# Differential attention with a soft mixture-of-experts branch, added to the input

A Trainium2 kernel in raw Bass, and a series of changes to it. Each change is traced through the code, then its result is given.

The kernel runs three phases, `setup_phase`, `main_phase` and `combine_phase`, each in its own `nc.Block()` with explicit semaphores between the engines. The setup builds the identity and mask, normalises `x`, transposes it and the router weights into `xT` and `phiT`, and splits operands into high and low parts. The main loop walks 128 attention steps `v`, three PSUM banks of `ps_s` per step: the tensor engine writes scores, `bank_max` on the Vector engine adds the mask and finds row maxima, `softmax_exp` on the Scalar engine takes exponentials in `e0` and `e1`, and Pool normalises them. Router logits, dispatch weights and combine weights for 32 token tiles run in the same loop, with combine weights spilled to `c_dram`. The last phase reloads those weights into `c_back`, mixes the expert outputs, and adds the attention result and `x`.

## The inputs

The reference program's inputs, by name, type and shape:

~~~text
L0_attn_x: float32 [16, 256, 128]
L0_attn_Wq: float32 [128, 2048]
L0_attn_Wk: float32 [128, 2048]
L0_attn_Wv: float32 [128, 2048]
L0_attn_Wo: float32 [1024, 128]
L0_attn_lq1: float32 [64]
L0_attn_lk1: float32 [64]
L0_attn_lq2: float32 [64]
L0_attn_lk2: float32 [64]
L0_ffn_phi_w: float32 [2048, 128]
L0_ffn_phi_b: float32 [2048]
L0_ffn_expert_w: float32 [64, 128, 128]
L0_ffn_expert_b: float32 [64, 128]
~~~

## The kernel

This version passes the check below. Parts that the changes do not touch are left out, as marked.

~~~python
from contextlib import ExitStack
import numpy as np
import concourse.bass as bass
from concourse import mybir
from concourse.alu_op_type import AluOpType as ALU
F32 = mybir.dt.float32
F32R = mybir.dt.float32r
BF16 = mybir.dt.bfloat16
ACT = mybir.ActivationFunctionType
AX = mybir.AxisListType
P = 128
NB, S, D = 16, 256, 128
NT = NB * S
NTT = NT // P
DH = 64
NH = 16
NHH = 2 * NH
G = 4
NG = NHH // G
GV = G * DH
NPAIR = NB // 2
PT = 2 * S
NU = NG * NPAIR
NV = 2 * NU
NE, NP_, NS_ = 64, 32, 2048
NST = NS_ // P
BK = 512
EB = BK // NP_
LAMBDA_INIT = 0.8
OUT_SCALE = 1.0 - LAMBDA_INIT
SCORE_SCALE = DH ** -0.5
EPS = 1e-5
MASKED = -1e30
HIGHEST = 3e38
ITER = NTT
EW = NE // 8
def wait(eng, sem, value):
    if value > 0:
        eng.wait_ge(sem, value)
def live(i, n):
    return 0 <= i < n
def f32(ap):
    return ap.bitcast(F32)
def product3(pe, out, w_hi, w_lo, m_hi, m_lo, start=True, stop=True):
    pe.matmul(out, w_hi, m_hi, start=start, stop=False, skip_group_check=True)
    pe.matmul(out, w_hi, m_lo, start=False, stop=False, skip_group_check=True)
    return pe.matmul(out, w_lo, m_hi, start=False, stop=stop, skip_group_check=True)
def group_view(w, g):
    return w.rearrange("p (s k r e d) -> k e p s r d", s=2, r=2, e=2, d=DH)[g // 2, g % 2]
# ... lines 50 to 71 left out
def values_high(nc, act, env, g):
    act.wait_ge(env["v_raw_in"], 16 * (g + 1))
    for scale, src, dst in value_halves(env):
        nc.scalar.activation(dst[0], src, ACT.Identity, scale=scale).then_inc(env["v_hi"], 1)
def values_low(nc, dve, env, g):
    for n, (scale, src, dst) in enumerate(value_halves(env)):
# ... lines 78 to 83 left out
def output_low(nc, dve, env, g):
    dve.wait_ge(env["wo_hi"], g + 1)
    nc.vector.tensor_tensor(env["wo_w"][1][:], env["wo_raw"][:], f32(env["wo_w"][0][:]), ALU.subtract
                            ).then_inc(env["wo_lo"], 1)
def setup_phase(nc, env):
    NBANK = 6
    with ExitStack() as ctx:
        def sb(name, shape, dt=F32):
            return ctx.enter_context(nc.sbuf_tensor(name, shape, dt))
        def sem(name):
            return ctx.enter_context(nc.semaphore(name))
# ... lines 95 to 107 left out
        ps = ctx.enter_context(nc.psum_tensor("ps_setup", [P, NBANK, BK], F32))
        x_loaded = [sem(f"x_loaded{c}") for c in range(4)]
        loaded = {n: sem("loaded_" + n) for n in ("phi", "l")}
        s_const = sem("s_const")
        job_done = sem("job_done")
        hi_out = sem("hi_out")
        lo_out = sem("lo_out")
        ln_step = sem("ln_step")
        var_root = sem("var_root")
        xn_dve, xn_act = sem("xn_dve"), sem("xn_act")
        lam_step = sem("lam_step")
        lam_exp = sem("lam_exp")
        ident, mask = env["ident"], env["mask"]
        xT, phiT, x_sb, neg_lam = env["xT"], env["phiT"], env["xn"], env["neg_lam"]
        x_tiles = env["x"].rearrange("(t p) d -> p t d", p=P)
        QT = NTT // 4
        N_DVE = 5
        jobs = [("phi", i) for i in range(4)] + [("x", i) for i in range(8)]
        def parts(kind, i):
            return [t[:, i * BK:(i + 1) * BK] for t in (phiT if kind == "phi" else xT)]
        block = ctx.enter_context(nc.Block())
        @block.sync
        def _(sp):
            for c in (0, 2):
                sp.dma_start(x_sb[:, c * QT:(c + 1) * QT, :], x_tiles[:, c * QT:(c + 1) * QT, :]
                             ).then_inc(x_loaded[c], 16)
            for i, v in enumerate(("lq1", "lk1", "lq2", "lk2")):
                sp.dma_start(lqk[:, i, :], env[v].partition_broadcast(P)).then_inc(loaded["l"], 16)
            sp.dma_start(phi_w[:], env["phi_w"].rearrange("(t p) d -> p t d", p=P)).then_inc(loaded["phi"], 16)
            load_output(sp, env, 0)
            sp.dma_start(env["bias"][:], env["phi_b"].partition_broadcast(P)).then_inc(env["bias_in"], 16)
            for q in range(2):
                sp.wait_ge(hi_out, 4 + q + 1)
                sp.wait_ge(lo_out, 4 + q + 1)
                for h in range(2):
                    sp.dma_start(f32(env["xs"][q][h][:]), f32(xT[h][:, q * PT:(q + 1) * PT])
                                 ).then_inc(env["xs_in"][q], 16)
                if q == 0:
                    for h in range(2):
                        sp.dma_start(f32(env["fx"][h][:]), f32(xT[h][:, 0:P])).then_inc(env["fx_in"], 16)
        @block.gpsimd
        def _(pool):
            nc.gpsimd.memset(ident[:], 0.0).then_inc(s_const, 1)
            nc.gpsimd.memset(mask[:], 0.0).then_inc(s_const, 1)
            pool.wait_ge(s_const, 2)
            nc.gpsimd.affine_select(out=ident[:], in_=ident[:], compare_op=ALU.not_equal, fill=1.0, base=0,
                                    pattern=[[-1, P]], channel_multiplier=1).then_inc(s_const, 1)
            nc.gpsimd.affine_select(out=mask[:, P:S], in_=mask[:, P:S], compare_op=ALU.is_ge, fill=MASKED, base=0,
                                    pattern=[[-1, P]], channel_multiplier=1).then_inc(s_const, 1)
            nc.gpsimd.memset(env["o_acc"][:], 0.0)
            nc.gpsimd.memset(env["xt_acc"][:], 0.0)
        @block.scalar
        def _(act):
            for c in (1, 3):
                act.dma_start(x_sb[:, c * QT:(c + 1) * QT, :], x_tiles[:, c * QT:(c + 1) * QT, :]
                              ).then_inc(x_loaded[c], 16)
            load_projections(act, env, 0)
            load_values(act, env, 0)
            def take_hi(n):
                act.wait_ge(job_done, n + 1)
                nc.scalar.activation(parts(*jobs[n])[0], ps[:, n % NBANK, :], ACT.Copy).then_inc(hi_out, 1)
            act.wait_ge(ln_step, 1)
            nc.scalar.activation(root[:], var[:], ACT.Sqrt).then_inc(var_root, 1)
            act.wait_ge(lam_step, 2)
            nc.scalar.activation(lexp[:], ldot[:], ACT.Exp).then_inc(lam_exp, 1)
            for n in range(4):
                take_hi(n)
            projections_high(nc, act, env, 0)
            act.wait_ge(ln_step, 7)
            for t in range(4 * N_DVE, NTT):
                ins = nc.scalar.activation(x_sb[:, t, :], x_sb[:, t, :], ACT.Identity, bias=shift[:, t:t + 1],
                                           scale=rstd[:, t:t + 1])
                if t % 4 == 3:
                    ins.then_inc(xn_act, 1)
            for n in range(4, len(jobs)):
                take_hi(n)
            act.wait_ge(lam_step, 4)
            values_high(nc, act, env, 0)
            output_high(nc, act, env, 0)
        @block.vector
        def _(dve):
# ... lines 189 to 197 left out
            dve.drain()
            nc.vector.tensor_scalar(var[:], mv[:, :, 1], EPS, None, ALU.add).then_inc(ln_step, 1)
            dve.wait_ge(loaded["l"], 64)
            nc.vector.tensor_tensor(lprod[:], lqk[:, 0:4:2, :], lqk[:, 1:4:2, :], ALU.mult).then_inc(lam_step, 1)
            dve.wait_ge(lam_step, 1)
            nc.vector.tensor_reduce(ldot[:], lprod[:], AX.X, ALU.add).then_inc(lam_step, 1)
            dve.wait_ge(var_root, 1)
            nc.vector.reciprocal(quot[:], root[:]).then_inc(ln_step, 1)
            dve.wait_ge(ln_step, 2)
            nc.vector.tensor_tensor(quot[:], quot[:], var[:], ALU.mult).then_inc(ln_step, 1)
            dve.wait_ge(ln_step, 3)
            nc.vector.tensor_tensor(quot[:], quot[:], root[:], ALU.add).then_inc(ln_step, 1)
            dve.wait_ge(ln_step, 4)
            nc.vector.tensor_scalar(quot[:], quot[:], 0.5, None, ALU.mult).then_inc(ln_step, 1)
# ... lines 212 to 216 left out
            for t in range(4 * N_DVE):
                ins = nc.vector.tensor_scalar(x_sb[:, t, :], x_sb[:, t, :], mv[:, t, 0:1], rstd[:, t:t + 1],
                                              ALU.subtract, ALU.mult)
                if t % 4 == 3:
                    ins.then_inc(xn_dve, 1)
            def take_lo(n):
                hi, lo = parts(*jobs[n])
# ... lines 224 to 229 left out
            nc.vector.tensor_tensor(lam[:], lexp[:, 0:1], lexp[:, 1:2], ALU.subtract).then_inc(lam_step, 1)
            dve.wait_ge(lam_step, 3)
            nc.vector.tensor_scalar(neg_lam[:], lam[:], LAMBDA_INIT, -OUT_SCALE, ALU.add, ALU.mult).then_inc(lam_step, 1)
            for n in range(4, len(jobs)):
                take_lo(n)
            values_low(nc, dve, env, 0)
            output_low(nc, dve, env, 0)
        @block.tensor
        def _(pe):
            pe.wait_ge(s_const, 4)
            for n, (kind, i) in enumerate(jobs):
                if n >= NBANK:
                    pe.wait_ge(hi_out, n - NBANK + 1)
                    pe.wait_ge(lo_out, n - NBANK + 1)
                if kind == "phi" and i == 0:
                    pe.wait_ge(loaded["phi"], 16)
                if kind == "x":
                    if i < N_DVE:
                        pe.wait_ge(xn_dve, i + 1)
                    else:
                        pe.wait_ge(xn_act, i - N_DVE + 1)
                for j in range(4):
                    src = phi_w if kind == "phi" else x_sb
                    mm = pe.transpose(ps[:, n % NBANK, j * P:(j + 1) * P], src[:, 4 * i + j, :], ident[:])
                mm.then_inc(job_done, 1)
def main_phase(nc, env):
    with ExitStack() as ctx:
        def sb(name, shape, dt=F32):
            return ctx.enter_context(nc.sbuf_tensor(name, shape, dt))
        def psum(name, banks):
            return ctx.enter_context(nc.psum_tensor(name, [P, banks, BK], F32))
        def sem(name):
            return ctx.enter_context(nc.semaphore(name))
# ... lines 263 to 300 left out
        NQ = NST // 4
        NDVE = NST // 2
        LAST = NTT - 1
        BANKS = (dict(v0=0, v1=1, wo=0, lg=1, xt=0),
# ... lines 305 to 308 left out
        SB = (1, 2, 0)
        def xt_bank(t, j):
            return j % 2 if t == LAST else BANKS[j]["xt"]
        def slot_of(i):
            return 2 * (i % 2) + i // 2
        def bank_of(buf, t, j):
            return buf[:, (t % 2) * NS_ + j * BK:(t % 2) * NS_ + (j + 1) * BK]
        def by_expert(ap):
            return ap.rearrange("p (e s) -> p e s", s=NP_)
        def back(it, j, n):
            return it + (j - n) // 4, (j - n) % 4
        ident, mask = env["ident"], env["mask"]
        xT, phiT, o_acc, xt_acc = env["xT"], env["phiT"], env["o_acc"], env["xt_acc"]
        m_all, c_all = env["m_all"], env["c_all"]
        x_sb, xs, a_w, v_w, wo_w = env["xn"], env["xs"], env["a_w"], env["v_w"], env["wo_w"]
        fx, bias, c_dram = env["fx"], env["bias"], env["c_dram"]
        PER = NPAIR // 2
        block = ctx.enter_context(nc.Block())
        def run(step):
            for it in range(ITER + 2):
                for j in range(4):
                    step(it, j, it // PER, it % PER)
        @block.sync
        def _(sp):
# ... lines 333 to 338 left out
            def load_tile(it):
                if live(it, NTT):
                    wait(sp, xt_mm, 4 * it)
                    wait(sp, lg_mm, 4 * (it + 1))
                if live(it + 1, NTT):
                    for h in range(2):
                        sp.dma_start(f32(fx[h][:]), f32(xT[h][:, (it + 1) * P:(it + 2) * P])).then_inc(fx_in, 16)
                if live(it, NTT):
                    sp.dma_start(fxn[:], x_sb[:, it, :]
                                 ).then_inc(fxn_in, 16)
            def store_weights(t, j):
                if live(t, NTT):
                    sp.wait_ge(c_exp, 4 * t + j + 1)
                    sp.dma_start(c_dram[t, j], bank_of(logit, t, j)).then_inc(c_stored[t % 2][j], 16)
            def iteration(it, kk, g):
                load_xs(2 * it + 2, 0, (2 * kk + 2) % NPAIR)
# ... lines 355 to 371 left out
            for q in range(2):
                sp.wait_ge(xs_in[q], 16 * NU)
            sp.wait_ge(fx_in, 32 * NTT)
            def load_experts(c):
# ... lines 376 to 380 left out
                load_weights(sp, env, n)
            iteration(ITER - 1, (ITER - 1) % PER, (ITER - 1) // PER)
            sp.wait_ge(fxn_in, 16 * NTT)
            load_experts(7)
            sp.wait_ge(xt_mm, 4 * LAST)
            per_tile = env["expert_b"].rearrange("(t r) h -> r t h", r=4)
            for r in range(4):
                sp.dma_start(env["eb"][NP_ * r:NP_ * (r + 1)], per_tile[r].partition_broadcast(NP_)
                             ).then_inc(env["eb_in"], 16)
            for n in range(4 * NTT - 6, 4 * NTT):
                store_weights(n // 4, n % 4)
            for r in range(2):
                for j in range(4):
                    sp.wait_ge(c_stored[r][j], 16 * (NTT // 2))
        @block.tensor
        def _(pe):
            last_use = {}
            def take_bank(b, by, count):
                if b in last_use:
                    wait(pe, *last_use[b])
                last_use[b] = (by, count)
# ... lines 402 to 413 left out
                    else:
                        src = e1[q][:, slot_of(2 * k + i // 2), 0:P]
                    mm = pe.transpose(bank[:, i * P:(i + 1) * P], src, ident[:])
                mm.then_inc(t_mm, 1)
            def scores(v, j, unit):
                b, q = j % 2, (j // 2) % 2
                if b == 0:
                    pe.wait_ge(qk_dve, 2 * (unit + 1))
                    pe.wait_ge(qk_act, 2 * (unit + 1))
                def head(i, tile):
                    rows, c0 = slice((i % 2) * DH, (i % 2 + 1) * DH), b * S
                    queries = qk[q][rows, i // 2, c0 + tile * P:c0 + (tile + 1) * P]
                    keys = qk[q][rows, 2 + i // 2, c0:c0 + (tile + 1) * P]
                    if tile == 0:
                        out = ps_s[:, 0, i * P:(i + 1) * P]
                    else:
                        out = ps_s[:, 1 + i % 2, (i // 2) * S:(i // 2 + 1) * S]
                    return pe.matmul(out, queries, keys, start=(i, tile) in ((0, 1), (1, 0), (1, 1)), stop=True,
                                     skip_group_check=True)
                def free(k):
                    wait(pe, max_done, 2 * G * (v - 1) + (2, 4, 8)[SB.index(k)])
                free(1)
                head(0, 1)
                free(0)
                head(1, 0)
                head(3, 0).then_inc(odd_half, 1)
                head(2, 1).then_inc(s_mm[1], 1)
                free(2)
                head(1, 1)
                head(3, 1).then_inc(s_mm[2], 1)
                pe.wait_ge(odd_half, v + 1)
                head(0, 0)
                head(2, 0).then_inc(s_mm[0], 1)
            def logits(t, j):
                pe.wait_ge(fx_in, 32 * (t + 1))
                out = take_bank(BANKS[j]["lg"], lg_out, 4 * t + j + 1)
                product3(pe, out, fx[0][:], fx[1][:], phiT[0][:, j * BK:(j + 1) * BK],
                         phiT[1][:, j * BK:(j + 1) * BK]).then_inc(lg_mm, 1)
            def dispatch(t, j):
                if j == 0:
                    pe.wait_ge(fxn_in, 16 * (t + 1))
                pe.wait_ge(d_norm, 4 * t + j + 1)
                out = take_bank(xt_bank(t, j), xt_out, 4 * t + j + 1)
                pe.matmul(out, fxn[:], bank_of(disp, t, j), start=True, stop=True).then_inc(xt_mm, 1)
            def output(v, j, unit):
                b, q = j % 2, (j // 2) % 2
# ... lines 460 to 483 left out
            def make_v(unit, q, g, half, b):
# ... lines 485 to 491 left out
                mm.then_inc(v_mm, 1)
            def times_wo(unit, g, b):
                pe.wait_ge(env["wo_hi"], g + 1)
                pe.wait_ge(env["wo_lo"], g + 1)
                pe.wait_ge(o_hi, unit + 1)
                pe.wait_ge(o_lo, unit + 1)
                out = take_bank(b, wo_out, unit + 1)
                product3(pe, out, wo_w[0][:], wo_w[1][:], o_t[0][:], o_t[1][:]).then_inc(wo_mm, 1)
            def step(it, j, g, kk):
# ... lines 501 to 528 left out
                    scores(v, j, unit)
                if v == NV + 1:
                    dispatch(LAST, 1)
                if live(v - 2, NV):
                    output(v - 2, (j + 2) % 4, unit - 1)
                if live(it, NTT):
                    logits(it, j)
                if live(it - 1, NTT) and v != NV + 1:
                    dispatch(it - 1, j)
                if v == NV + 3:
                    times_wo(NU - 1, NG - 1, BANKS[2]["wo"])
            for i in range(G):
                project(0, 0, 0, i, i % 2)
            run(step)
            for c in range(NQ):
                pe.wait_ge(clip_done, c + 1)
                for t in range(4 * c, 4 * c + 4):
                    mm = pe.transpose(free_banks[c][:, (t % 4) * P:(t % 4 + 1) * P], xt_acc[:, t * P:(t + 1) * P],
                                      ident[:])
                mm.then_inc(xs_mm, 1)
# ... lines 549 to 565 left out
        def _(act):
            def transposed_out(v, q, k):
                if live(v, NV):
                    act.wait_ge(t_mm, 3 * v + k + 1)
                    wait(act, av_mm, v)
                    nc.scalar.activation(pT[:, k, :], ps_t[:, (q + k) % 2, :], ACT.Copy).then_inc(t_out, 1)
            def softmax_exp(v, j):
                q = j % 2
                wait(act, t_mm, 3 * (v - 1))
                wait(act, inv_done, v - 1)
                done = 2 * G * v
                for n, k in enumerate(SB):
                    for i in range(G if k == 0 else 2):
                        done += 1
                        act.wait_ge(max_done, done)
                        h = i if k == 0 else 2 * (k - 1) + i
                        c = h if k == 0 else G + h
                        dst = e0[q][:, h, :] if k == 0 else e1[q][:, h, :]
                        ins = nc.scalar.activation(dst, dst, ACT.Exp,
                                                   bias=neg_max[:, q, c:c + 1], scale=-1.0, accum_out=total[:, q, c:c + 1])
                    ins.then_inc(exp_done, 1)
            def take_v(unit, j, half):
                if live(unit, NU):
                    act.wait_ge(v_mm, 2 * unit + half + 1)
                    wait(act, av_mm, 2 * (unit - 1))
                    nc.scalar.activation(v_sb[(j // 2) % 2][:, 2 * half:2 * half + 2, :],
                                         ps_tu[:, BANKS[j][f"v{half}"], :].rearrange("p (t n) -> p t n", t=2),
                                         ACT.Copy).then_inc(v_out, 1)
            def take_keys(unit, q, i, b):
                act.wait_ge(qk_mm, G * unit + i + 1)
                nc.scalar.activation(qk[q][:, i, :], ps_tu[:, b, :], ACT.Copy).then_inc(qk_act, 1)
            def step(it, j, g, kk):
# ... lines 598 to 616 left out
                if live(t, NTT):
                    act.wait_ge(c_sub, 4 * t + jj + 1)
                    bank = bank_of(logit, t, jj)
                    nc.scalar.activation(bank, bank, ACT.Exp).then_inc(c_exp, 1)
                t, jj = back(it, j, 1)
                if live(t, NTT):
                    act.wait_ge(d_sub, 4 * t + jj + 1)
                    bank = bank_of(disp, t, jj)
                    nc.scalar.activation(bank, bank, ACT.Exp).then_inc(d_exp, 1)
                if live(v, NV):
                    softmax_exp(v, j)
# ... lines 628 to 645 left out
            for c in range(NQ):
                part = xslot[:, 4 * c:4 * c + 4, :]
                if 4 * c < NDVE:
                    act.wait_ge(xhat, c + 1)
                    nc.scalar.activation(part, part, ACT.Tanh).then_inc(th, 1)
                else:
                    for t in range(4 * c, 4 * c + 4):
                        ins = nc.scalar.activation(xslot[:, t, :], xslot[:, t, :], ACT.Tanh, bias=shift[:, t:t + 1],
                                                   scale=rstd[:, t:t + 1])
                    ins.then_inc(th, 1)
            for c in range(NQ):
                act.wait_ge(xh_mm, c + 1)
                nc.scalar.activation(xhT[:, c * BK:(c + 1) * BK], free_banks[c], ACT.Copy).then_inc(xh_out, 1)
            for c in range(NQ):
                act.wait_ge(y_out, c + 1)
                part = slice(4 * c, 4 * c + 4)
                nc.scalar.activation(env["y_t"][0][:, part, :], env["eb"][:, part, :], ACT.Copy).then_inc(y_hi, 1)
        @block.vector
        def _(dve):
            def bank_max(v, j):
                q = j % 2
                for n, k in enumerate(SB):
                    dve.wait_ge(s_mm[k], v + 1)
                    if n == 0:
                        wait(dve, exp_done, 3 * (v - 1))
                    heads, width, here = (G, P, mask[:, P:S]) if k == 0 else (2, S, mask[:])
                    c = 0 if k == 0 else G + 2 * (k - 1)
                    for i in range(heads):
                        part = ps_s[:, k, i * width:(i + 1) * width]
                        dst = e0[q][:, i, :] if k == 0 else e1[q][:, 2 * (k - 1) + i, :]
                        nc.vector.tensor_tensor_reduce(out=dst, in0=part, in1=here, scale=-1.0, scalar=HIGHEST,
                                                       op0=ALU.add, op1=ALU.min, accum_out=neg_max[:, q, c + i:c + i + 1]
                                                       ).then_inc(max_done, 1)
            def take_queries(unit, q, i, b):
                dve.wait_ge(qk_mm, G * unit + i + 1)
                nc.vector.tensor_scalar(qk[q][:, i, :], ps_tu[:, b, :], SCORE_SCALE, None, ALU.mult
                                        ).then_inc(qk_dve, 1)
            def next_queries(it, j, i):
                unit = 2 * it + j // 2 + 1
                if live(unit, NU):
                    take_queries(unit, (j // 2 + 1) % 2, i, BANKS[j][f"p{i}"])
            def take_slots(t, j):
                if live(t, NTT):
                    dve.wait_ge(xt_mm, 4 * t + j + 1)
                    wait(dve, xt_out, 4 * (t - 1) + j + 1)
                    acc = xt_acc[:, j * BK:(j + 1) * BK]
                    nc.vector.tensor_tensor(acc, ps_tu[:, xt_bank(t, j), :], acc, ALU.add).then_inc(xt_out, 1)
            def inverse(v, q):
                if live(v, NV):
                    dve.wait_ge(exp_done, 3 * v + 3)
                    wait(dve, norm_done, v - 1)
                    nc.vector.reciprocal(inv[:, q, :], total[:, q, :]).then_inc(inv_done, 1)
            def take_logits(t, j):
                if t == 0 and j == 0:
                    dve.wait_ge(bias_in, 16)
                dve.wait_ge(lg_mm, 4 * t + j + 1)
                if t >= 2:
                    dve.wait_ge(c_bank, 3 * (t - 2) + max(j, 1))
                    dve.wait_ge(c_stored[t % 2][j], 16 * (t // 2))
                nc.vector.tensor_tensor(bank_of(logit, t, j), ps_tu[:, BANKS[j]["lg"], :],
                                        bias[:, j * BK:(j + 1) * BK], ALU.add).then_inc(lg_out, 1)
            def group_max(t, j):
                n = 4 * t + j
                dve.wait_ge(lg_out, n + 1)
                wait(dve, d_sub, n - 3)
                nc.vector.tensor_reduce(gmax[:, j, :], by_expert(bank_of(logit, t, j)), AX.X,
                                        ALU.max).then_inc(g_done, 1)
            def slot_max(t, j):
                if live(t, NTT) and j > 0:
                    wait(dve, m_bank, 3 * t + j - 1)
                    wait(dve, m_done, t)
                    before = bank_of(logit, t, 0) if j == 1 else m_run[:]
                    nc.vector.tensor_tensor(m_run[:], before, bank_of(logit, t, j), ALU.max).then_inc(m_bank, 1)
            def slot_max_end(t):
                if live(t, NTT):
                    dve.wait_ge(m_bank, 3 * (t + 1))
                    wait(dve, m_done, t)
                    nc.vector.tensor_reduce(m_all[:, t % 2 * NP_:(t % 2 + 1) * NP_],
                                            m_run[:].rearrange("p (e s) -> p s e", s=NP_), AX.X,
                                            ALU.max).then_inc(m_done, 1)
            def dispatch_sum(t, j):
                if live(t, NTT):
                    dve.wait_ge(d_exp, 4 * t + j + 1)
                    nc.vector.tensor_reduce(dsum[:, j, :], by_expert(bank_of(disp, t, j)), AX.X,
                                            ALU.add).then_inc(d_sum, 1)
            def dispatch_inverse(t, j):
                if live(t, NTT):
# ... lines 733 to 736 left out
            def slot_sum(t):
                if live(t, NTT):
                    dve.wait_ge(c_bank, 3 * (t + 1))
                    wait(dve, c_sum, t)
                    nc.vector.tensor_reduce(c_all[:, t * NP_:(t + 1) * NP_],
                                            by_expert(c_run[:]).rearrange("p e s -> p s e"), AX.X,
                                            ALU.add).then_inc(c_sum, 1)
            def slot_inverse(t):
                if live(t, NTT):
                    dve.wait_ge(c_sum, t + 1)
                    part = c_all[:, t * NP_:(t + 1) * NP_]
                    nc.vector.reciprocal(part, part).then_inc(c_inv, 1)
            def take_wo(unit, b):
                dve.wait_ge(wo_mm, unit + 1)
                wait(dve, wo_out, unit)
                o = o_acc[:, (unit % NPAIR) * PT:(unit % NPAIR + 1) * PT]
                nc.vector.tensor_tensor(o, ps_tu[:, b, :], o, ALU.add).then_inc(wo_out, 1)
            def step(it, j, g, kk):
                v = 4 * it + j
# ... lines 756 to 797 left out
            for c in range(NQ):
                dve.wait_ge(xt_out, 4 * LAST + c + 1)
                part = xt_acc[:, c * BK:(c + 1) * BK]
                nc.vector.tensor_scalar(part, part, -33000.0, 65000.0, ALU.max, ALU.min).then_inc(clip_done, 1)
            for t in range(NST):
                if t % 4 == 0:
# ... lines 804 to 808 left out
            dve.drain()
            nc.vector.tensor_scalar(var[:], mv[:, :, 1], EPS, None, ALU.add).then_inc(ln2, 1)
            dve.wait_ge(root_done, 1)
            nc.vector.reciprocal(quot[:], root[:]).then_inc(ln2, 1)
            dve.wait_ge(ln2, 2)
            nc.vector.tensor_tensor(quot[:], quot[:], var[:], ALU.mult).then_inc(ln2, 1)
            dve.wait_ge(ln2, 3)
            nc.vector.tensor_tensor(quot[:], quot[:], root[:], ALU.add).then_inc(ln2, 1)
            dve.wait_ge(ln2, 4)
            nc.vector.tensor_scalar(quot[:], quot[:], 0.5, None, ALU.mult).then_inc(ln2, 1)
# ... lines 819 to 823 left out
            for t in range(NDVE):
                ins = nc.vector.tensor_scalar(xslot[:, t, :], xslot[:, t, :], mv[:, t, 0:1], rstd[:, t:t + 1],
                                              ALU.subtract, ALU.mult)
                if t % 4 == 3:
                    ins.then_inc(xhat, 1)
            for j in range(1, 4):
                dve.wait_ge(c_exp, 4 * LAST + j + 1)
                wait(dve, c_bank, 3 * LAST + j - 1)
                so_far = bank_of(logit, LAST, 0) if j == 1 else c_run[:]
                nc.vector.tensor_tensor(c_run[:], so_far, bank_of(logit, LAST, j), ALU.add).then_inc(c_bank, 1)
            slot_sum(LAST)
            dve.wait_ge(env["eb_in"], 64)
            eb, y_t = env["eb"], env["y_t"]
            for c in range(NQ + 1):
                if c < NQ:
                    dve.wait_ge(y_mm, c + 1)
                    part = slice(4 * c, 4 * c + 4)
                    nc.vector.tensor_tensor(eb[:, part, :], free_banks[c].rearrange("p (t h) -> p t h", t=4),
                                            eb[:, part, :], ALU.add).then_inc(y_out, 1)
                if c > 0:
                    dve.wait_ge(y_hi, c)
# ... lines 845 to 847 left out
        @block.gpsimd
        def _(pool):
            def step(it, j, g, kk):
                v = 4 * it + j
                t, jj = back(it, j, 1)
                if live(t, NTT):
                    pool.wait_ge(g_done, 4 * t + jj + 1)
                    wait(pool, xt_mm, 4 * (t - 2) + jj + 1)
                    nc.gpsimd.tensor_tensor(by_expert(bank_of(disp, t, jj)), by_expert(bank_of(logit, t, jj)),
                                            gmax[:, jj, :].unsqueeze(2).to_broadcast([P, EB, NP_]),
                                            ALU.subtract).then_inc(d_sub, 1)
                if live(v - 1, NV):
                    q = (j + 1) % 2
                    pool.wait_ge(inv_done, v)
                    nc.gpsimd.tensor_tensor(e0[q][:], e0[q][:], inv[:, q, 0:G].unsqueeze(2)
                                            .to_broadcast([P, G, P]), ALU.mult)
                    nc.gpsimd.tensor_tensor(e1[q][:], e1[q][:], inv[:, q, G:2 * G].unsqueeze(2)
                                            .to_broadcast([P, G, S]), ALU.mult).then_inc(norm_done, 1)
                def add_banks():
                    t, jj = back(it, j, 7)
                    if live(t, LAST) and jj > 0:
                        pool.wait_ge(c_exp, 4 * t + jj + 1)
                        wait(pool, c_bank, 3 * t + jj - 1)
                        wait(pool, c_sum, t)
                        so_far = bank_of(logit, t, 0) if jj == 1 else c_run[:]
                        nc.gpsimd.tensor_tensor(c_run[:], so_far, bank_of(logit, t, jj), ALU.add).then_inc(c_bank, 1)
                if it < ITER:
                    add_banks()
                t, jj = back(it, j, 2)
                if live(t, NTT):
                    pool.wait_ge(d_inv, 4 * t + jj + 1)
                    bank = by_expert(bank_of(disp, t, jj))
                    nc.gpsimd.tensor_tensor(bank, bank, dinv[:, jj, :].unsqueeze(2).to_broadcast([P, EB, NP_]),
                                            ALU.mult).then_inc(d_norm, 1)
                if it >= ITER:
                    add_banks()
                t, jj = back(it, j, 5)
                if live(t, NTT):
                    pool.wait_ge(m_done, t + 1)
                    bank = by_expert(bank_of(logit, t, jj))
                    nc.gpsimd.tensor_tensor(bank, bank, m_all[:, t % 2 * NP_:(t % 2 + 1) * NP_].unsqueeze(1)
                                            .to_broadcast([P, EB, NP_]), ALU.subtract).then_inc(c_sub, 1)
            run(step)
            for c in range(2):
                pool.wait_ge(env["c_back_in"][c], 16)
                for i in range(4):
                    ins = normalise(nc.gpsimd, env, c, i)
                ins.then_inc(env["by_pool"], 1)
def expert_weights(env, first, count):
    place, at = env["ew"][first // EW]
    at += (first % EW) * D
    return place[:, at:at + count * D].rearrange("p (n d) -> p n d", d=D)
def normalise(eng, env, c, i):
    part = env["c_back"][c % len(env["c_back"])][:, i, :].rearrange("p (e s) -> p e s", s=NP_)
    t = 4 * (c // 4) + i
    return eng.tensor_tensor(part, part, env["c_all"][:, t * NP_:(t + 1) * NP_].unsqueeze(1)
                             .to_broadcast([P, EB, NP_]), ALU.mult)
def load_weights(eng, env, n):
    p, j = divmod(n, 4)
    q = n % len(env["c_back"])
    eng.dma_start(env["c_back"][q], env["c_dram"][4 * p:4 * p + 4, j].rearrange("t p n -> p t n")
                  ).then_inc(env["c_back_in"][q], 16)
def combine_phase(nc, env):
    with ExitStack() as ctx:
        def sb(name, shape, dt=F32):
            return ctx.enter_context(nc.sbuf_tensor(name, shape, dt))
        def psum(name, banks):
            return ctx.enter_context(nc.psum_tensor(name, [P, banks, BK], F32))
        def sem(name):
            return ctx.enter_context(nc.semaphore(name))
        RL = 5
        R = 6
        LAG = 4
        NC = NST * NPAIR
# ... lines 922 to 933 left out
        NB_ = len(c_back)
        x_pair = env["x"].rearrange("(n t p) d -> n p t d", p=P, t=4)
        out_pair = env["out"].rearrange("(n t p) d -> n p t d", p=P, t=4)
        NG_ = 4 * NPAIR
        def shares(c):
            return 2 <= c < NG_ and c % 4 > 0
        def shared(c):
            return sum(shares(k) for k in range(c))
        block = ctx.enter_context(nc.Block())
        @block.sync
        def _(sp):
            def exchange(p):
                if p < NPAIR:
                    wait(sp, res_done, p - 1)
                    sp.dma_start(xres[:, p % 2], x_pair[p]).then_inc(x_in[p % 2], 16)
                if p > 0:
                    sp.wait_ge(res_done, p)
                    sp.dma_start(out_pair[p - 1], res[:, (p - 1) % 2]).then_inc(stored[(p - 1) % 2], 16)
            for n in range(2, NB_):
                load_weights(sp, env, n)
            for n in range(NB_, 4 * NPAIR + NB_):
                if n < 4 * NPAIR:
                    sp.wait_ge(ct_mm, 4 * (n - NB_ + 1))
                    load_weights(sp, env, n)
                if (n - NB_) % 4 == 2:
                    exchange((n - NB_) // 4)
            exchange(NPAIR)
            for q in range(2):
                sp.wait_ge(stored[q], 16 * NPAIR // 2)
        @block.gpsimd
        def _(pool):
            for c in range(2, NG_):
                pool.wait_ge(c_back_in[c % NB_], 16 * (c // NB_ + 1))
                for i in range(3 if shares(c) else 4):
                    ins = normalise(nc.gpsimd, env, c, i)
                ins.then_inc(by_pool, 1)
        @block.tensor
        def _(pe):
            def untranspose(p):
                pe.wait_ge(fin_done, p + 1)
                wait(pe, res_done, p)
                for i in range(4):
                    mm = pe.transpose(ps_f[:, 0, i * P:(i + 1) * P], fin[:, i * P:(i + 1) * P], ident[:])
                mm.then_inc(f_mm, 1)
            def turn(n):
                c, st = divmod(n, 4)
                if st == 0:
                    pe.wait_ge(by_pool, c + 1)
                    wait(pe, by_dve, shared(c + 1))
                wait(pe, c_low, n - RL + 1)
                for i in range(4):
                    mm = pe.transpose(ps_c[:, n % RL, i * P:(i + 1) * P], c_back[c % NB_][:, i, st * P:(st + 1) * P],
                                      ident[:])
                mm.then_inc(ct_mm, 1)
            def mix(n):
                p, st = divmod(n, NST)
                pe.wait_ge(c_low, n + 1)
                if st == 0:
                    wait(pe, fin_done, p - 1)
                product3(pe, ps_y[:, p % 2, :], y_t[0][:, st, :], y_t[1][:, st, :], c_hi[:, n % R, :],
                         c_lo[:, n % R, :], start=(st == 0), stop=(st == NST - 1)).then_inc(y_mm, 1)
            for n in range(NC + LAG):
                if n < NC:
                    turn(n)
                if n >= LAG:
                    mix(n - LAG)
                if n % NST == 8 and n > NST:
                    untranspose(n // NST - 1)
            untranspose(NPAIR - 1)
        @block.scalar
        def _(act):
            for n in range(NC):
                act.wait_ge(ct_mm, n + 1)
                wait(act, y_mm, n - R + 1)
                nc.scalar.activation(c_hi[:, n % R, :], ps_c[:, n % RL, :], ACT.Copy).then_inc(c_high, 1)
        @block.vector
        def _(dve):
            def add_x(p):
                dve.wait_ge(f_mm, p + 1)
                dve.wait_ge(x_in[p % 2], 16 * (p // 2 + 1))
                wait(dve, stored[p % 2], 16 * (p // 2))
                nc.vector.tensor_tensor(res[:, p % 2], ps_f[:, 0, :].rearrange("p (t d) -> p t d", t=4),
                                        xres[:, p % 2], ALU.add).then_inc(res_done, 1)
            def finish(p):
                dve.wait_ge(y_mm, NST * (p + 1))
                wait(dve, f_mm, p)
                nc.vector.tensor_tensor(fin[:], ps_y[:, p % 2, :], o_acc[:, p * PT:(p + 1) * PT],
                                        ALU.add).then_inc(fin_done, 1)
            for n in range(NC):
                p, st = divmod(n, NST)
                c = n // 4 + 1
                if n % 4 == 0 and shares(c):
                    dve.wait_ge(c_back_in[c % NB_], 16 * (c // NB_ + 1))
                    normalise(nc.vector, env, c, 3).then_inc(by_dve, 1)
                dve.wait_ge(c_high, n + 1)
                wait(dve, y_mm, n - R + 1)
                nc.vector.tensor_tensor(c_lo[:, n % R, :], ps_c[:, n % RL, :], f32(c_hi[:, n % R, :]),
                                        ALU.subtract).then_inc(c_low, 1)
                if st == LAG + 2 and p > 0:
                    finish(p - 1)
                if st == 11 and p > 0:
                    add_x(p - 1)
            finish(NPAIR - 1)
            add_x(NPAIR - 1)
def shared_buffers(nc, ctx, env):
    def sb(name, shape, dt=F32):
        return ctx.enter_context(nc.sbuf_tensor(name, shape, dt))
    env["xs"] = [[sb(f"xs{q}{h}", [P, PT], F32R) for h in range(2)] for q in range(2)]
    env["a_raw"] = sb("a_raw", [P, G * P])
    env["v_raw"] = sb("v_raw", [P, GV])
    env["wo_raw"] = sb("wo_raw", [P, D])
    env["a_w"] = [sb(f"a_w{h}", [P, G * P], F32R) for h in range(2)]
    env["v_w"] = [sb(f"v_w{h}", [P, GV], F32R) for h in range(2)]
    env["wo_w"] = [sb(f"wo_w{h}", [P, D], F32R) for h in range(2)]
    env["fx"] = [sb(f"fx{h}", [P, P], F32R) for h in range(2)]
    env["bias"] = sb("bias", [P, NS_])
    env["neg_lam"] = sb("neg_lam", [P, 1])
    env["mask"] = sb("mask", [P, S], BF16)
    env["m_all"] = sb("m_all", [P, 2 * NP_])
def build(nc, x, wq, wk, wv, wo, lq1, lk1, lq2, lk2, phi_w, phi_b, expert_w, expert_b, out):
    with ExitStack() as ctx:
        def sb(name, shape, dt=F32):
            return ctx.enter_context(nc.sbuf_tensor(name, shape, dt))
        env = dict(x=x.rearrange("b s d -> (b s) d"), wq=wq, wk=wk, wv=wv, wo=wo, lq1=lq1, lk1=lk1, lq2=lq2, lk2=lk2,
                   phi_w=phi_w, phi_b=phi_b, expert_w=expert_w, expert_b=expert_b,
                   out=out.rearrange("b s d -> (b s) d"))
        def sem(name):
            return ctx.enter_context(nc.semaphore(name))
        for name in ("a_raw_in", "v_raw_in", "wo_raw_in", "a_hi", "a_lo", "v_hi", "v_lo", "wo_hi", "wo_lo", "fx_in",
                     "bias_in"):
            env[name] = sem(name)
        env["xs_in"] = [sem("xs_in0"), sem("xs_in1")]
        env["c_dram"] = nc.dram_tensor("c_scratch", [NTT, 4, P, BK], F32, kind="Internal").ap()
        env["ident"] = sb("ident", [P, P])
        xn = env["xn"] = sb("xn", [P, NTT, D])
        xT = env["xT"] = [sb(f"xT{h}", [P, NT], F32R) for h in range(2)]
        phiT = env["phiT"] = [sb(f"phiT{h}", [P, NS_], F32R) for h in range(2)]
        logit = env["logit"] = sb("logit", [P, 2 * NS_])
        disp = env["disp"] = sb("disp", [P, 2 * NS_])
        env["o_acc"] = sb("o_acc", [P, NT])
        env["xt_acc"] = sb("xt_acc", [P, NS_])
        env["c_all"] = sb("c_all", [P, NTT * NP_])
        for name in ("ew_in", "eb_in", "by_pool"):
            env[name] = sem(name)
        env["c_back_in"] = [sem(f"c_back_in{q}") for q in range(4)]
        span = EW * D
        rows = xn[:].rearrange("p t d -> p (t d)")
        env["ew"] = [(f32(xT[h][:]), n * span) for h in range(2) for n in range(2)] + [(rows, n * span) for n in range(4)]
        env["eb"] = disp[:, 0:NS_].rearrange("p (t d) -> p t d", d=D)
        env["y_t"] = [phiT[h][:].rearrange("p (t d) -> p t d", d=D) for h in range(2)]
        env["c_back"] = [f32(xT[h][:, NT // 2:NT]).rearrange("p (t n) -> p t n", t=4) for h in range(2)]
        with ExitStack() as inner:
            shared_buffers(nc, inner, env)
            setup_phase(nc, env)
            main_phase(nc, env)
        env["c_back"] += [sb(f"c_back{q}", [P, 4, BK])[:] for q in range(2, 4)]
        combine_phase(nc, env)
_INS = ["L0_attn_x", "L0_attn_Wq", "L0_attn_Wk", "L0_attn_Wv", "L0_attn_Wo", "L0_attn_lq1", "L0_attn_lk1",
        "L0_attn_lq2", "L0_attn_lk2", "L0_ffn_phi_w", "L0_ffn_phi_b", "L0_ffn_expert_w", "L0_ffn_expert_b"]
def kernel(**inputs):
# ... lines 1094 to 1097 left out
    for name in _INS:
        a = np.ascontiguousarray(inputs[name])
        arrays[f"in_{name}"] = a
        args.append(nc.dram_tensor(f"in_{name}", a.shape, mybir.dt.from_np(a.dtype), kind="ExternalInput").ap())
    out = nc.dram_tensor("out_dram", (NB, S, D), F32, kind="ExternalOutput").ap()
# ... lines 1103 to 1106 left out
~~~

## The check

Each version is built for the chip and then run in the instruction-level simulator with its race detector on. The run must end, and the outputs must be finite and agree with the reference within bounds. A version can fail by a data race (a PSUM bank conflict among them), a semaphore race, a deadlock, NaN or inf, wrong values, a read of memory that it has not written, or a refusal by the build. The simulator fills memory that was never written with NaN and refuses most reads of bytes that still belong to an earlier tile.

## Change 1, to the kernel above

~~~diff
--- before.py
+++ after.py
@@ -117,7 +117,7 @@
         xn_dve, xn_act = sem("xn_dve"), sem("xn_act")
         lam_step = sem("lam_step")
         lam_exp = sem("lam_exp")
-        ident, mask = env["ident"], env["mask"]
+        ident, identb, mask = env["ident"], env["identb"], env["mask"]
         xT, phiT, x_sb, neg_lam = env["xT"], env["phiT"], env["xn"], env["neg_lam"]
         x_tiles = env["x"].rearrange("(t p) d -> p t d", p=P)
         QT = NTT // 4
@@ -147,11 +147,13 @@
                         sp.dma_start(f32(env["fx"][h][:]), f32(xT[h][:, 0:P])).then_inc(env["fx_in"], 16)
         @block.gpsimd
         def _(pool):
-            nc.gpsimd.memset(ident[:], 0.0).then_inc(s_const, 1)
+            for t in (ident, identb):
+                nc.gpsimd.memset(t[:], 0.0).then_inc(s_const, 1)
             nc.gpsimd.memset(mask[:], 0.0).then_inc(s_const, 1)
-            pool.wait_ge(s_const, 2)
-            nc.gpsimd.affine_select(out=ident[:], in_=ident[:], compare_op=ALU.not_equal, fill=1.0, base=0,
-                                    pattern=[[-1, P]], channel_multiplier=1).then_inc(s_const, 1)
+            pool.wait_ge(s_const, 3)
+            for t in (ident, identb):
+                nc.gpsimd.affine_select(out=t[:], in_=t[:], compare_op=ALU.not_equal, fill=1.0, base=0,
+                                        pattern=[[-1, P]], channel_multiplier=1).then_inc(s_const, 1)
             nc.gpsimd.affine_select(out=mask[:, P:S], in_=mask[:, P:S], compare_op=ALU.is_ge, fill=MASKED, base=0,
                                     pattern=[[-1, P]], channel_multiplier=1).then_inc(s_const, 1)
             nc.gpsimd.memset(env["o_acc"][:], 0.0)
@@ -236,7 +238,7 @@
             output_low(nc, dve, env, 0)
         @block.tensor
         def _(pe):
-            pe.wait_ge(s_const, 4)
+            pe.wait_ge(s_const, 6)
             for n, (kind, i) in enumerate(jobs):
                 if n >= NBANK:
                     pe.wait_ge(hi_out, n - NBANK + 1)
@@ -317,7 +319,7 @@
             return ap.rearrange("p (e s) -> p e s", s=NP_)
         def back(it, j, n):
             return it + (j - n) // 4, (j - n) % 4
-        ident, mask = env["ident"], env["mask"]
+        ident, identb, mask = env["ident"], env["identb"], env["mask"]
         xT, phiT, o_acc, xt_acc = env["xT"], env["phiT"], env["o_acc"], env["xt_acc"]
         m_all, c_all = env["m_all"], env["c_all"]
         x_sb, xs, a_w, v_w, wo_w = env["xn"], env["xs"], env["a_w"], env["v_w"], env["wo_w"]
@@ -1048,6 +1050,7 @@
     env["fx"] = [sb(f"fx{h}", [P, P], F32R) for h in range(2)]
     env["bias"] = sb("bias", [P, NS_])
     env["neg_lam"] = sb("neg_lam", [P, 1])
+    env["identb"] = sb("identb", [P, P], BF16)
     env["mask"] = sb("mask", [P, S], BF16)
     env["m_all"] = sb("m_all", [P, 2 * NP_])
 def build(nc, x, wq, wk, wv, wo, lq1, lk1, lq2, lk2, phi_w, phi_b, expert_w, expert_b, out):
~~~

The change adds a BF16 identity buffer `identb`, built on the Pool queue beside `ident`, and raises the waits on `s_const` to 3 and 6. Two things are to be checked: whether the increments of `s_const` make 3 mean that all three memsets are done and 6 that all three selects are done, and whether `identb` is allocated before `setup_phase` and `main_phase` look it up and fits in SBUF.

Three memsets, on `ident`, `identb` and `mask`, each add one to `s_const`. The selects that also add to it stand behind `pool.wait_ge(s_const, 3)` on the same queue, so only the memsets can bring the count to 3, and at 3 all of them are done. The three selects then add one each. That makes 3 + 3 = 6, so `pe.wait_ge(s_const, 6)` is reached, and only when every select, the one on `ident` included, has completed.

`shared_buffers` creates `env["identb"]`, and `build` calls it before `setup_phase` and `main_phase`, so both lookups find the key. A `[P, P]` BF16 tensor takes 256 bytes per partition. The other buffers that `build` and `shared_buffers` hold through these phases sum to 156,420 bytes. The main loop's operands `qk`, `e0`, `e1`, `pT`, `v_sb`, `o_t`, `fxn`, `m_run`, `c_run`, `gmax`, `dsum` and `dinv` come to 52,480 at four bytes an element. With `identb` the sum is 209,156 of about 212,992 usable bytes, which leaves 3,836 for small buffers such as `neg_max`, `total` and `inv`, 64 bytes each.

Verdict: it passes the check.

Result: the version passed the check.

## Change 2, on top of change 1

This one passes the check and is taken as given; some later changes start from it.

~~~diff
--- before.py
+++ after.py
@@ -433,7 +433,7 @@
                     return pe.matmul(out, queries, keys, start=(i, tile) in ((0, 1), (1, 0), (1, 1)), stop=True,
                                      skip_group_check=True)
                 def free(k):
-                    wait(pe, max_done, 2 * G * (v - 1) + (2, 4, 8)[SB.index(k)])
+                    wait(pe, exp_done, 3 * (v - 1) + SB.index(k) + 1)
                 free(1)
                 head(0, 1)
                 free(0)
~~~

## Change 3, on top of change 2

~~~diff
--- before.py
+++ after.py
@@ -577,13 +577,14 @@
                 wait(act, inv_done, v - 1)
                 done = 2 * G * v
                 for n, k in enumerate(SB):
-                    for i in range(G if k == 0 else 2):
+                    heads, width = (G, P) if k == 0 else (2, S)
+                    for i in range(heads):
                         done += 1
                         act.wait_ge(max_done, done)
                         h = i if k == 0 else 2 * (k - 1) + i
                         c = h if k == 0 else G + h
                         dst = e0[q][:, h, :] if k == 0 else e1[q][:, h, :]
-                        ins = nc.scalar.activation(dst, dst, ACT.Exp,
+                        ins = nc.scalar.activation(dst, ps_s[:, k, i * width:(i + 1) * width], ACT.Exp,
                                                    bias=neg_max[:, q, c:c + 1], scale=-1.0, accum_out=total[:, q, c:c + 1])
                     ins.then_inc(exp_done, 1)
             def take_v(unit, j, half):
@@ -674,8 +675,7 @@
                     c = 0 if k == 0 else G + 2 * (k - 1)
                     for i in range(heads):
                         part = ps_s[:, k, i * width:(i + 1) * width]
-                        dst = e0[q][:, i, :] if k == 0 else e1[q][:, 2 * (k - 1) + i, :]
-                        nc.vector.tensor_tensor_reduce(out=dst, in0=part, in1=here, scale=-1.0, scalar=HIGHEST,
+                        nc.vector.tensor_tensor_reduce(out=part, in0=part, in1=here, scale=-1.0, scalar=HIGHEST,
                                                        op0=ALU.add, op1=ALU.min, accum_out=neg_max[:, q, c + i:c + i + 1]
                                                        ).then_inc(max_done, 1)
             def take_queries(unit, q, i, b):
~~~

The change makes `bank_max` write its negated, masked scores back into `ps_s`, and makes `softmax_exp` read them there instead of from `e0` and `e1`. Two things are to be checked: whether the Scalar engine's reads of a `ps_s` bank are kept apart from `bank_max`'s accesses to other heads of that bank, and whether `free(k)` holds the next scores back until those reads are done.

`bank_max` takes bank 1 first, with two `tensor_tensor_reduce` instructions, on `ps_s` columns 0 to 255 and 256 to 511 of that bank. Each adds one to `max_done`. In step 0 `softmax_exp` waits for `max_done` at 1, and its first activation now reads columns 0 to 255 from `ps_s`. At 1 only the first reduction is known to be complete. The second reads and, with `out=part`, writes the other half of the same 2 KiB bank, on all 128 partitions. Nothing orders it with the activation.

By the Trainium skill, "PSUM — Partial Sum Buffer", two engines on one bank and quadrant collide even at disjoint columns, and the colliding read can return wrong data.

`free(k)` waits for `exp_done` at `3 * (v - 1) + SB.index(k) + 1`, raised by the last activation of bank `k`. The Scalar queue is in order, so its reads of that bank are done and the next scores are held back. That place holds; the first bank of step 0 is already a data race between Vector and Scalar.

Verdict: it fails with a data race.

Result: the version failed with a data race.

~~~text
PsumBankConflict: PSUM bank conflict (core 0): Activation READ(ps_s) and the earlier DVE WRITE(ps_s) both use PSUM bank 3, partitions 0-31, and nothing orders them: the earlier instruction is DVE instruction #116 and engine Activation is only synchronized with DVE instructions through #115. Two engines may not access one 2048-byte PSUM bank within the same 32-partition quadrant at the same time, reads included and whether or not their bytes overlap (here partitions 0-127 on DVE and 0-127 on Activation): the bank is one single-ported RAM per partition and the hardware does not arbitrate. On trn2 the NEFF runs to completion and NRT reports TRAINIUM_NC_ERROR_TYPE_PSUM_COLLISION (NRT_EXEC_COMPLETED_WITH_ERR, code 1004), a colliding read can return corrupted data and a colliding Activation or DVE write is mostly dropped; measured for every pairing of a PE write, an Activation read or write and a DVE read or write in one block, clean across quadrants and across banks. Order the two with a semaphore wait, or put them on different banks. (neuron-cc's scheduler fences such pairs, in a pass concourse does not run; Tile serializes the accesses to each PSUM bank.)
[cut]
~~~

## Change 4, to the kernel above

~~~diff
--- before.py
+++ after.py
@@ -387,8 +387,16 @@
             for r in range(4):
                 sp.dma_start(env["eb"][NP_ * r:NP_ * (r + 1)], per_tile[r].partition_broadcast(NP_)
                              ).then_inc(env["eb_in"], 16)
-            for n in range(4 * NTT - 6, 4 * NTT):
+            sp.wait_ge(xt_mm, 4 * NTT)
+            load_weights(sp, env, 2)
+            for n in range(4 * NTT - 6, 4 * LAST):
                 store_weights(n // 4, n % 4)
+            for j in range(4):
+                sp.wait_ge(c_stored[0][j], 16 * (NTT // 2))
+            sp.wait_ge(c_bank, 3 * LAST)
+            load_weights(sp, env, 3)
+            for j in range(4):
+                store_weights(LAST, j)
             for r in range(2):
                 for j in range(4):
                     sp.wait_ge(c_stored[r][j], 16 * (NTT // 2))
@@ -535,8 +543,6 @@
                     logits(it, j)
                 if live(it - 1, NTT) and v != NV + 1:
                     dispatch(it - 1, j)
-                if v == NV + 3:
-                    times_wo(NU - 1, NG - 1, BANKS[2]["wo"])
             for i in range(G):
                 project(0, 0, 0, i, i % 2)
             run(step)
~~~

The change issues `load_weights` for 2 and 3 within `main_phase`, reorders the last `store_weights` calls around them, and removes the `times_wo` call at `v == NV + 3`. Two things are to be checked: whether `wo_mm` still reaches every count that `take_wo` waits for, unit `NU - 1` included, and whether the `c_back` buffer each load selects is free, with `c_back_in` counts matching their waiters.

`NU` is 8 * 8 = 64, and `take_wo` for unit 63 waits for `wo_mm` at 64, one count per `times_wo`. The deleted line called `times_wo(NU - 1, ...)`, so that wait is left one short and would stall the Vector queue. `dispatch(it - 1, j)` for the last tile stands ahead of the deleted call in the step, so `xt_mm` still reaches 4 * 32 = 128.

The sync queue then passes `sp.wait_ge(xt_mm, 4 * NTT)` and issues load 2. `build` lengthens `env["c_back"]` only after `main_phase`, so its length is 2, `q` is 2 % 2 = 0, and the DMA writes `c_back[0]`, the upper half of `xT[0]`. Pool's `normalise` multiplies chunk 0 in place there once `c_back_in[0]` reaches 16.

Those products follow Pool's `run(step)`. On Pool, `xt_mm` at 128 rests on `d_norm`, raised inside `run(step)`, so it does not cover them. Two writes to the same bytes of `xT[0]` are unordered: a data race. Neither the load nor those products wait on `wo_mm`, so the missing count does not keep the race from being met.

Verdict: it fails with a data race.

Result: the version failed with a data race.

~~~text
RaceCondition: Single-core race (core 0)
WRITE(xT0) without proper synchronization with prior op WRITE(xT0) which is Pool instruction #746, but this WRITE is only synchronized with Pool instructions through #739. The current op is SDMA packets on HWDGE queue of SP (qSPDynamicHW) engines 0,1,2,3,4,5,6,7,8,9,10,11,12,13,14,15 (#405 on engine 0).
Prior Instruction I-21578 :  PL TensorTensor wait:S[c_back_in0]>=16 out=[dt.float32@xT0_set+2048:[[4096, 128], [1, 512]]] in=[dt.float32@xT0_set+2048:[[4096, 128], [1, 512]], dt.float32@c_all_set:[[1024, 128], [0, 16], [1, 32]]] op=AluOpType.mult 
[cut]
~~~

## Change 5, on top of change 2

~~~diff
--- before.py
+++ after.py
@@ -31,7 +31,6 @@
 SCORE_SCALE = DH ** -0.5
 EPS = 1e-5
 MASKED = -1e30
-HIGHEST = 3e38
 ITER = NTT
 EW = NE // 8
 def wait(eng, sem, value):
@@ -154,8 +153,8 @@
             for t in (ident, identb):
                 nc.gpsimd.affine_select(out=t[:], in_=t[:], compare_op=ALU.not_equal, fill=1.0, base=0,
                                         pattern=[[-1, P]], channel_multiplier=1).then_inc(s_const, 1)
-            nc.gpsimd.affine_select(out=mask[:, P:S], in_=mask[:, P:S], compare_op=ALU.is_ge, fill=MASKED, base=0,
-                                    pattern=[[-1, P]], channel_multiplier=1).then_inc(s_const, 1)
+            nc.gpsimd.affine_select(out=mask[:], in_=mask[:], compare_op=ALU.is_ge, fill=MASKED, base=0,
+                                    pattern=[[0, G], [-1, P]], channel_multiplier=1).then_inc(s_const, 1)
             nc.gpsimd.memset(env["o_acc"][:], 0.0)
             nc.gpsimd.memset(env["xt_acc"][:], 0.0)
         @block.scalar
@@ -422,6 +421,13 @@
                 if b == 0:
                     pe.wait_ge(qk_dve, 2 * (unit + 1))
                     pe.wait_ge(qk_act, 2 * (unit + 1))
+                for n, k in enumerate(SB):
+                    wait(pe, exp_done, 3 * (v - 1) + n + 1)
+                    heads = G if k == 0 else 2
+                    masked = ps_s[:, k, :].rearrange("p (h t) -> p h t", h=heads)
+                    if k > 0:
+                        masked = masked[:, :, P:S]
+                    pe.matmul(masked, identb[:], mask[:, 0:heads, :], start=True, stop=False, skip_group_check=True)
                 def head(i, tile):
                     rows, c0 = slice((i % 2) * DH, (i % 2 + 1) * DH), b * S
                     queries = qk[q][rows, i // 2, c0 + tile * P:c0 + (tile + 1) * P]
@@ -430,17 +436,11 @@
                         out = ps_s[:, 0, i * P:(i + 1) * P]
                     else:
                         out = ps_s[:, 1 + i % 2, (i // 2) * S:(i // 2 + 1) * S]
-                    return pe.matmul(out, queries, keys, start=(i, tile) in ((0, 1), (1, 0), (1, 1)), stop=True,
-                                     skip_group_check=True)
-                def free(k):
-                    wait(pe, exp_done, 3 * (v - 1) + SB.index(k) + 1)
-                free(1)
+                    return pe.matmul(out, queries, keys, start=False, stop=True, skip_group_check=True)
                 head(0, 1)
-                free(0)
                 head(1, 0)
                 head(3, 0).then_inc(odd_half, 1)
                 head(2, 1).then_inc(s_mm[1], 1)
-                free(2)
                 head(1, 1)
                 head(3, 1).then_inc(s_mm[2], 1)
                 pe.wait_ge(odd_half, v + 1)
@@ -575,11 +575,10 @@
                 q = j % 2
                 wait(act, t_mm, 3 * (v - 1))
                 wait(act, inv_done, v - 1)
-                done = 2 * G * v
                 for n, k in enumerate(SB):
-                    for i in range(G if k == 0 else 2):
-                        done += 1
-                        act.wait_ge(max_done, done)
+                    act.wait_ge(max_done, 3 * v + n + 1)
+                    heads, width = (G, P) if k == 0 else (2, S)
+                    for i in range(heads):
                         h = i if k == 0 else 2 * (k - 1) + i
                         c = h if k == 0 else G + h
                         dst = e0[q][:, h, :] if k == 0 else e1[q][:, h, :]
@@ -670,14 +669,11 @@
                     dve.wait_ge(s_mm[k], v + 1)
                     if n == 0:
                         wait(dve, exp_done, 3 * (v - 1))
-                    heads, width, here = (G, P, mask[:, P:S]) if k == 0 else (2, S, mask[:])
+                    heads = G if k == 0 else 2
                     c = 0 if k == 0 else G + 2 * (k - 1)
-                    for i in range(heads):
-                        part = ps_s[:, k, i * width:(i + 1) * width]
-                        dst = e0[q][:, i, :] if k == 0 else e1[q][:, 2 * (k - 1) + i, :]
-                        nc.vector.tensor_tensor_reduce(out=dst, in0=part, in1=here, scale=-1.0, scalar=HIGHEST,
-                                                       op0=ALU.add, op1=ALU.min, accum_out=neg_max[:, q, c + i:c + i + 1]
-                                                       ).then_inc(max_done, 1)
+                    nc.vector.tensor_reduce(neg_max[:, q, c:c + heads],
+                                            ps_s[:, k, :].rearrange("p (h t) -> p h t", h=heads),
+                                            AX.X, ALU.max, negate=True).then_inc(max_done, 1)
             def take_queries(unit, q, i, b):
                 dve.wait_ge(qk_mm, G * unit + i + 1)
                 nc.vector.tensor_scalar(qk[q][:, i, :], ps_tu[:, b, :], SCORE_SCALE, None, ALU.mult
@@ -1051,7 +1047,7 @@
     env["bias"] = sb("bias", [P, NS_])
     env["neg_lam"] = sb("neg_lam", [P, 1])
     env["identb"] = sb("identb", [P, P], BF16)
-    env["mask"] = sb("mask", [P, S], BF16)
+    env["mask"] = sb("mask", [P, G, P], BF16)
     env["m_all"] = sb("m_all", [P, 2 * NP_])
 def build(nc, x, wq, wk, wv, wo, lq1, lk1, lq2, lk2, phi_w, phi_b, expert_w, expert_b, out):
     with ExitStack() as ctx:
~~~

The change adds the mask to `ps_s` by a matmul with `identb`, accumulates the scores onto it, and replaces the per-head `tensor_tensor_reduce` by one `tensor_reduce` per bank. Two things are to be checked: whether the `e0` and `e1` slices that `softmax_exp` reads hold the scores with the sign `scale=-1.0` expects, and whether each mask matmul's `start=True` prepares all columns its bank's `start=False` heads write.

`bank_max` now issues one `tensor_reduce` per bank, whose output is `neg_max[:, q, c:c + heads]`. The instruction that wrote `dst` in `e0` or `e1` is deleted, while `softmax_exp` keeps `activation(dst, dst, ACT.Exp, ...)`. In step 0 bank 1 comes first. `max_done` reaches 1 as awaited, and the activation reads `e1[0][:, 0, :]`. The other printed writers come later: the activation itself, and Pool's multiply, which waits for `inv_done` at 1, raised only after `exp_done` reaches 3. The slice was never written, so it holds no score of either sign, and the simulator refuses the read.

The mask matmul writes all 512 columns of bank 0, and columns 128 to 255 and 384 to 511 of banks 1 and 2. Its `start=True` clears the written-bits of the whole bank and sets them where it writes. The `start=False` heads follow in tensor program order, adding on masked columns and overwriting the others. `ps_s` is therefore prepared correctly; its scores just never reach `e1`.

Verdict: it reads memory that it has not written, or goes out of bounds.

Result: the version read memory that it had not written, or went out of bounds.

~~~text
RuntimeError: Attempt to read data for sbuf tensor e10 (id: 58) accessed memory that's uninitialized
~~~

## Change 6, to the kernel above

~~~diff
--- before.py
+++ after.py
@@ -573,11 +573,10 @@
                 q = j % 2
                 wait(act, t_mm, 3 * (v - 1))
                 wait(act, inv_done, v - 1)
-                done = 2 * G * v
                 for n, k in enumerate(SB):
-                    for i in range(G if k == 0 else 2):
-                        done += 1
-                        act.wait_ge(max_done, done)
+                    act.wait_ge(max_done, 3 * v + n + 1)
+                    heads, width = (G, P) if k == 0 else (2, S)
+                    for i in range(heads):
                         h = i if k == 0 else 2 * (k - 1) + i
                         c = h if k == 0 else G + h
                         dst = e0[q][:, h, :] if k == 0 else e1[q][:, h, :]
~~~

The change makes `softmax_exp` wait on `max_done` once per bank, at `3 * v + n + 1`, instead of once per head. Two things are to be checked: whether that count, under the increments `bank_max` makes, implies that every head of the bank has its `e0` or `e1` slice and `neg_max` written, and whether `free(k)` counts `max_done` in the same unit as `bank_max`.

`bank_max` attaches `.then_inc(max_done, 1)` to every head: two for bank 1, two for bank 2 and four for bank 0, eight per step. In step 0 the new wait for bank 1 is `max_done` at 1, which the first `tensor_tensor_reduce` alone satisfies. Two activations follow with no wait between them. The first reads `e1[0][:, 0, :]`, which is complete. The second reads `e1[0][:, 1, :]` and column 5 of `neg_max`, both written by the second reduction, whose completion would bring the count to 2.

Nothing orders that Vector write before the Scalar read, so it is a data race in the first bank of step 0. The other banks are short too: they wait for 2 and 3 where 4 and 8 are needed. In step 1 the waits 4, 5 and 6 lie below the 8 that step 0 alone produces.

`free(k)` waits for `2 * G * (v - 1)` plus 2, 4 or 8, which is eight per step in heads, the unit in which `bank_max` counts. `ps_s` stays guarded; only `softmax_exp` counts banks.

Verdict: it fails with a data race.

Result: the version failed with a data race.

~~~text
RaceCondition: Single-core race (core 0)
READ(e10) without proper synchronization with prior op WRITE(e10) which is DVE instruction #116, but this READ is only synchronized with DVE instructions through #115.
Prior Instruction I-14230 : DVE TENSOR_TENSOR_REDUCE_ADD_MIN out=[dt.float32@e10_set+256:[[1024, 128], [1, 256]], dt.float32@neg_max_set+5:[[16, 128], [1, 1]]] in=[dt.float32@ps_s_set+768:[[1536, 128], [1, 256]], dt.bfloat16@mask_set:[[256, 128], [1, 256]], 300000000000000000000000000000000000000, -1] isa_opcode=174 verify=True op_name=TENSOR_TENSOR_REDUCE_ADD_MIN rd1_en=True subdim=0 shape=CustomDveShape.TTSS imm2=0.0 row=1 perf_max=0 stateful=False 
[cut]
~~~

## Change 7, on top of change 2

~~~diff
--- before.py
+++ after.py
@@ -577,13 +577,14 @@
                 wait(act, inv_done, v - 1)
                 done = 2 * G * v
                 for n, k in enumerate(SB):
-                    for i in range(G if k == 0 else 2):
+                    heads, width = (G, P) if k == 0 else (2, S)
+                    for i in range(heads):
                         done += 1
                         act.wait_ge(max_done, done)
                         h = i if k == 0 else 2 * (k - 1) + i
                         c = h if k == 0 else G + h
                         dst = e0[q][:, h, :] if k == 0 else e1[q][:, h, :]
-                        ins = nc.scalar.activation(dst, dst, ACT.Exp,
+                        ins = nc.scalar.activation(dst, ps_s[:, k, i * width:(i + 1) * width], ACT.Exp,
                                                    bias=neg_max[:, q, c:c + 1], scale=-1.0, accum_out=total[:, q, c:c + 1])
                     ins.then_inc(exp_done, 1)
             def take_v(unit, j, half):
~~~

The change makes `softmax_exp` read its input from `ps_s` instead of from `e0` and `e1`, while `bank_max` stays as it was. Two things are to be checked: whether the values in `ps_s` carry the mask and the sign that `scale=-1.0` and `neg_max` assume, and whether the Scalar engine's reads of a bank are kept apart from `bank_max`'s reads of that bank's remaining heads.

`ps_s` holds the plain products of queries and keys. `bank_max` applies the mask and the factor -1 inside `tensor_tensor_reduce` and writes the result to `dst` in `e0` or `e1`; `neg_max` is the minimum of those negated values, minus the row maximum. With `scale=-1.0` the activation on `ps_s` computes exp(-score - maximum), unmasked. These values are wrong, but outputs are compared only after the run.

`bank_max` reads bank 1 first, as two heads on columns 0 to 255 and 256 to 511, each adding one to `max_done`. In step 0 `softmax_exp` waits for `max_done` at 1 and then reads columns 0 to 255 of that bank. Count 1 covers only the first head. The Vector engine may still be reading the second head from the same 2 KiB bank on all 128 partitions, and nothing orders the two reads.

Two engines may not use one bank and quadrant together, reads against reads and disjoint columns included: the hardware does not arbitrate, and colliding reads return wrong data. The conflict in step 0 is a data race, met before any output is compared.

Verdict: it fails with a data race.

Result: the version failed with a data race.

~~~text
PsumBankConflict: PSUM bank conflict (core 0): Activation READ(ps_s) and the earlier DVE READ(ps_s) both use PSUM bank 3, partitions 0-31, and nothing orders them: the earlier instruction is DVE instruction #116 and engine Activation is only synchronized with DVE instructions through #115. Two engines may not access one 2048-byte PSUM bank within the same 32-partition quadrant at the same time, reads included and whether or not their bytes overlap (here partitions 0-127 on DVE and 0-127 on Activation): the bank is one single-ported RAM per partition and the hardware does not arbitrate. On trn2 the NEFF runs to completion and NRT reports TRAINIUM_NC_ERROR_TYPE_PSUM_COLLISION (NRT_EXEC_COMPLETED_WITH_ERR, code 1004), a colliding read can return corrupted data and a colliding Activation or DVE write is mostly dropped; measured for every pairing of a PE write, an Activation read or write and a DVE read or write in one block, clean across quadrants and across banks. Order the two with a semaphore wait, or put them on different banks. (neuron-cc's scheduler fences such pairs, in a pass concourse does not run; Tile serializes the accesses to each PSUM bank.)
[cut]
~~~
